# A change to a kernel

A Trainium2 kernel in raw Bass. Each change is traced through the code before it is run; then its result is given, and at the end why.

## The inputs

From the reference program:

~~~python
kernel_name = 'mk_adj_resnorm_d4_adj_r2_9ef161'
~~~

The reference program's inputs, by name, type and shape:

~~~text
x: float32 [64, 128, 384]
adj: float32 [64, 128, 128]
L0_gnn_W_left: float32 [384, 384]
L0_gnn_b_left: float32 [384]
L0_gnn_W_self: float32 [384, 384]
L0_gnn_b_self: float32 [384]
L0_gnn_W_right: float32 [384, 384]
L0_gnn_b_right: float32 [384]
L0_gnn_gamma: float32 [384]
L0_gnn_beta: float32 [384]
L1_gnn_Wq: float32 [384, 384]
L1_gnn_Wk: float32 [384, 384]
L1_gnn_Wv: float32 [384, 384]
L1_gnn_bv: float32 [384]
L1_gnn_Wo: float32 [384, 384]
L1_gnn_bo: float32 [384]
L2_gnn_W_left: float32 [2, 384, 384]
L2_gnn_W_right: float32 [2, 384, 384]
L2_gnn_W_lin: float32 [2, 384, 384]
L2_gnn_b_lin: float32 [2, 384]
L2_gnn_ln_a: float32 [2, 384]
L2_gnn_ln_b: float32 [2, 384]
L3_gnn_Wl: float32 [2, 384, 384]
L3_gnn_bl: float32 [2, 384]
L3_gnn_Ws: float32 [2, 384, 384]
L3_gnn_bs: float32 [2, 384]
L3_gnn_Wr: float32 [2, 384, 384]
L3_gnn_br: float32 [2, 384]
L3_gnn_ln_w: float32 [2, 384]
L3_gnn_ln_b: float32 [2, 384]
~~~

## The kernel

This version passes the check below. Parts that the changes do not touch are left out, as marked.

~~~python
import concourse.bass as bass
from concourse import mybir
from contextlib import ExitStack
from collections import namedtuple
G, N, D = 64, 128, 384
KT = D // 128
# ... lines 7 to 13 stand in the diff
BO = 2 * PAIRS
fp32 = mybir.dt.float32
fp32r = mybir.dt.float32r
ALU = mybir.AluOpType
# ... lines 18 to 22 left out
def is_live(K, c):
    return not isinstance(K, int) or 0 <= 2 * K + c < G
Programs = namedtuple("Programs", "sync tensor scalar gpsimd vector")
def part_by_part(body, following):
    return [(p, late) for pair in zip(body, following) for late, p in enumerate(pair)]
# ... lines 28 to 32 left out
def run(eng, bodies, orders=None):
# ... lines 34 to 36 left out
    orders = orders or [part_by_part] * (len(bodies) - 1)
    for body, following, order in zip(bodies, bodies[1:] + [()], orders + [head_at(0)]):
# ... lines 39 to 46 left out
        for c in range(2 * U):
            for part, late in shared:
                part(eng, *((0, c - HEAD_STEPS) if late else (LAST, c)))
def program(nc, x_in, adj_in, w_in, bias_in, gain_in, out, scratch):
    ctx = ExitStack()
    with ctx:
        core = Core(nc, ctx, x_in, adj_in, w_in, bias_in, gain_in)
        here, bank = core.arena, core.banks
        first = digcn_tiles(here.beside(), "first")
        beside_exps = here.beside()
        core.mats.append([weight_tiles(beside_exps, f"last{m}", N if m == 0 else 0) for m in range(3)])
        exps = exp_tiles(here, "exp")
# ... lines 59 to 72 stand in the diff
            def _(sp):
                setup_sync(core, sp)
                sp.dma_start(attn.bias_v[:, :], core.bias_in[3].unsqueeze(0).to_broadcast([128, D]))\
                    .then_inc(core.sem("bias_v"), 16)
                run(sp, [(s.sync,) for s in stages])
                for i in range(2):
                    sp.wait_ge(d5.sem(f"stored{i}"), d5.moved("stored", LAST, U - 2 + i, 2, 16))
# ... lines 80 to 86 stand in the diff
                setup_scalar(core, act)
                run(act, [s.scalar for s in stages], [head_at(0), head_at(2), part_by_part, head_at(0), part_by_part])
            @block.gpsimd
            def _(pool):
# ... lines 91 to 110 left out
WEIGHTS = [(0, 3), (3, 4), (7, 3), (10, 3), (13, 3), (16, 3)]
# ... lines 112 to 119 left out
class Core:
    def __init__(self, nc, ctx, x_in, adj_in, w_in, bias_in, gain_in):
        self.nc, self.ctx, self.sems, self.users = nc, ctx, {}, {}
# ... lines 123 to 125 left out
        sb = self.arena.tile
        self.ident = sb("ident", [128, 128])
        self.upper = sb("upper", [128, 128])
        self.lower = sb("lower", [128, 128])
        self.lowtri = sb("lowtri", [128, 128])
        self.pick = sb("pick", [128, NB], fp32r)
# ... lines 132 to 137 stand in the diff
        self.x = sb("x", [128, U, D])
        self.res = sb("res", [128, U, D])
        self.adj = sb("adj", [128, U, N])
        self.y = sb("y", [128, 2, D])
        self.o = sb("o", [128, 2, D])
        self.banks = [ctx.enter_context(nc.psum_tensor(f"bank{i}", [128, 512], fp32)) for i in range(8)]
    def scalar(self, k):
        return self.scalars[:, k:k + 1]
    def sem(self, name):
        if name not in self.sems:
            self.sems[name] = self.ctx.enter_context(self.nc.semaphore(name))
        return self.sems[name]
    def bias_product(self, pe, out, m):
        pe.matmul(out, self.pick[:, m:m + 1].to_broadcast([128, 128]), self.bias[:, :], start=True, stop=False)
    def pieces(self, n, m):
        return KT * (sum(w[1] for w in WEIGHTS[:n]) + m)
    def weights(self, n):
        return [[columns(t, w.margin) for t in (w.hi, w.lo)] for w in self.mats[n]]
    def load_weights(self, sp, n):
        first, count = WEIGHTS[n]
        for m in range(count):
            sp.dma_start(columns(self.mats[n][m].raw, self.mats[n][m].margin), self.w_in[first + m])\
                .then_inc(self.sem(f"w_loaded{m}"), 16)
    def split_hi(self, act, n, m, kt):
        w = self.mats[n][m]
        act.wait_ge(self.sem(f"w_loaded{m}"), 16 * sum(m < w[1] for w in WEIGHTS[:n + 1]))
        act.activation(columns(w.hi, w.margin)[:, kt], columns(w.raw, w.margin)[:, kt], ACT.Copy)\
            .then_inc(self.sem("w_hi"), 1)
    def split_lo(self, eng, n, m, kt):
        w = self.mats[n][m]
        hi, raw, lo = (columns(t, w.margin)[:, kt] for t in w[:3])
        eng.wait_ge(self.sem("w_hi"), self.pieces(n, m) + kt + 1)
        eng.tensor_tensor(lo, raw, hi.bitcast(fp32), ALU.subtract).then_inc(self.sem("w_lo"), 1)
    def next_split(self, eng, split, n, K, c):
        if n + 1 == len(WEIGHTS) or not isinstance(K, int):
# ... lines 173 to 179 left out
            if piece in range(0 if K == 0 else early, pieces):
                split(eng, n + 1, piece // KT, piece % KT)
    def weights_ready(self, pe, n):
# ... lines 183 to 189 stand in the diff
    sp.dma_start(core.gain[:, slots], core.gain_in[rows].unsqueeze(0).to_broadcast([128, rows.stop - rows.start, D]))\
        .then_inc(core.sem("gain_loaded"), 16)
def setup_gpsimd(core, pool):
    s = core.sem
    for t in (core.ident, core.upper, core.lower, core.lowtri):
        pool.memset(t[:, :], 0.0 if t is core.ident else 1.0).then_inc(s("consts"), 1)
    pool.wait_ge(s("consts"), 4)
    for t, op, fill in ((core.ident, ALU.not_equal, 1.0), (core.lowtri, ALU.is_ge, 0.0), (core.lower, ALU.is_gt, 0.0)):
        pool.affine_select(out=t[:, :], in_=t[:, :], compare_op=op, fill=fill, base=0,
                           pattern=[[-1, 128]], channel_multiplier=1).then_inc(s("consts"), 1)
    pool.affine_select(out=core.upper[:, :], in_=core.upper[:, :], compare_op=ALU.is_gt, fill=0.0, base=0,
                       pattern=[[1, 128]], channel_multiplier=-1).then_inc(s("consts"), 1)
# ... lines 202 to 208 stand in the diff
            core.split_hi(act, 0, m, kt)
def setup_vector(core, dve):
    dve.memset(core.bias_raw[:, :], 0.0).then_inc(core.sem("bias_clear"), 1)
    p = slice(LO_ROW, LO_ROW + NB)
    dve.wait_ge(core.sem("bias_hi"), 1)
    dve.tensor_tensor(core.bias[p], core.bias_raw[p], core.bias[p].bitcast(fp32), ALU.subtract)\
        .then_inc(core.sem("bias_ready"), 1)
# ... lines 216 to 221 stand in the diff
RINGS = {"d": {"x": ("xT32", 1), "adj": ("delta", 1), "res": ("y", 1)},
         "a": {"x": ("xT32", 1), "adj": ("a_parts", 4), "res": ("y", 1)},
         "e": {"x": ("xT32", 1), "adj": ("mask_r", 1), "res": ("y", 1)}}
COMMON = ("y", "bn2", "agg2", "veps2", "rstd2", "nmr2", "stored0", "stored1")
class Phase:
    def __init__(self, core, kind, prev, n, closing):
        self.core, self.kind, self.prev, self.n, self.closing, self.bases = core, kind, prev, n, closing, {}
# ... lines 229 to 231 left out
        for name in COMMON if closing else ("y", "stored0", "stored1"):
# ... lines 233 to 241 left out
    def sem(self, name):
        self.base(name)
        return self.core.sem(self.key(name))
    def upto(self, name, K, c, per=1, extra=0):
        if isinstance(K, int):
            c = min(c, G - 1 - 2 * K)
        count = K * (2 * per) + (self.base(name) + c + 1) * per + extra
        return max(count, 0) if isinstance(K, int) else count
    def pairs(self, name, K, c, per=1, extra=0):
        if isinstance(K, int):
# ... lines 252 to 257 left out
    def every(self, name, per=1):
        return self.sem(name), (self.base(name) + G) * per
    def every_pair(self, name, per=1):
        return self.sem(name), (self.base(name) + G) // 2 * per
    def follows(self, kind, K, c, at=0):
        return isinstance(K, int) and K == 0 and c == at and self.prev is not None and self.prev.kind == kind
    def slot_free(self, ring, K, c, slots=U):
        if isinstance(K, int) and 2 * K + c < slots and self.prev and self.prev.kind != self.kind:
            name, per = RINGS[self.prev.kind][ring]
            return self.prev.sem(name), self.prev.upto(name, LAST, c, per=per)
        name, per = RINGS[self.kind][ring]
        return self.sem(name), self.upto(name, K, c - slots, per=per)
# ... lines 270 to 278 left out
    def y_free(self, eng, K, c):
        if self.prev and isinstance(K, int) and K == 0 and 0 <= c < 2:
            if self.prev.closing:
# ... lines 282 to 284 left out
    def o_free(self, eng, K, c):
        if self.prev and isinstance(K, int) and K == 0 and 0 <= c < 2:
# ... lines 287 to 289 left out
def mm3(pe, out, lhs, rhs, first, last):
    pe.matmul(out, lhs[0], rhs[0], start=first, stop=False)
    pe.matmul(out, lhs[0], rhs[1], start=False, stop=False)
    return pe.matmul(out, lhs[1], rhs[0], start=False, stop=last)
def tile_of(dram, K, c):
    if isinstance(K, int):
# ... lines 296 to 303 left out
def place_blocks(core, sp, K, c):
    early = isinstance(K, int) and 2 * K + c < BLOCKED_FIRST
    placed = tile_of(core.adj_blocks, K, c).rearrange("(b i) (a j) -> a i b j", b=4, a=4)
    graph = tile_of(core.adj_in, K, c).rearrange("(a i) (b j) -> a i b j", a=4, b=4)
    for a in range(4):
        sp.dma_start(placed[a], graph[a]).then_inc(core.sem("blocked_first" if early else "blocked"), 16)
def blocks_placed(core, sp, K, c):
# ... lines 311 to 317 stand in the diff
    hL = [sb(f"hL{i}", [128, 2, D], fp32r) for i in "hl"]
    hR = [sb(f"hR{i}", [128, 2, D], fp32r) for i in "hl"]
    selfp = sb("selfp", [128, 2, D])
    delta = sb("delta", [128, 2, N])
    dscr = sb("dscr", [128, N])
    eT = sb("eT", [128, 2, N])
# ... lines 324 to 342 stand in the diff
        at = c % 2 * (N + D)
        return [t[:, :, at:at + N] for t in (core.mats[n][0].hi, core.mats[n][0].lo)]
    def xT_and_weight(c):
# ... lines 346 to 350 left out
    def left_of(c):
        at = N - c % 2 * N
        return bL[:, at:at + D]
    def sync(sp, K, c):
        result, event = (o, "o") if closing else (y, "y")
        if is_live(K, c - 4):
            sp.wait_ge(S(event), T(event, K, c - 4))
            sp.dma_start(tile_of(dst, K, c - 4), result[:, c % 2]).then_inc(S(f"stored{c % 2}"), 16)
        if is_live(K, c + 3):
# ... lines 360 to 362 left out
            load_blocks(sp, x[:, sl], x_src, K, c + 3, S(f"blocks{sl}"))
# ... lines 364 to 367 left out
        if n == 0 and isinstance(K, int) and K == 0 and c == 0:
            load_gains(core, sp, slice(0, BO), slice(0, BO))
            load_gains(core, sp, slice(BO, BO + 1), slice(10, 11))
        if isinstance(K, int) and K == 0 and c == 4 and n + 1 < len(WEIGHTS):
            if prev:
                sp.wait_ge(*prev.every("o"))
            core.load_weights(sp, n + 1)
        if closing and is_live(K, c + 1):
            sl = (c + 1) % U
# ... lines 377 to 394 stand in the diff
            pe.wait_ge(*prev.every_pair("g_lo", per=KT))
            pe.wait_ge(*prev.every("h_lo"))
        if ph.follows("e", K, c, at=1):
            pe.wait_ge(*prev.every("ea"))
        if is_live(K, c - 1):
            pe.wait_ge(S("delta"), T("delta", K, c - 1))
            pe.wait_ge(S("eT"), T("eT", K, c - 2))
            if n == 0 and isinstance(K, int) and K == LAST and c in (3, 4):
                pe.wait_ge(ph.next.sem("qk"), ph.next.upto("qk", 0, c - 3, per=2))
            pe.transpose(bE[:, 0:N], delta[:, (c - 1) % 2], core.ident[:, :]).then_inc(S("eT_ps"), 1)
    def projections(pe, K, c):
        if isinstance(K, int) and K == 0 and c == 0:
            core.weights_ready(pe, n)
        if is_live(K, c):
            pe.wait_ge(S("xT_lo"), T("xT_lo", K, c))
            pe.wait_ge(S("hL_lo"), T("hL_lo", K, c - 1))
            scores_and_left(pe, c).then_inc(S("hL_ps"), 1)
# ... lines 412 to 417 stand in the diff
    def context(pe, K, c):
        if is_live(K, c - 1):
# ... lines 420 to 428 stand in the diff
            turned_hi(act, K, c)
    def turned_hi(act, K, c):
        if is_live(K, c + 1):
            act.wait_ge(S("xT32"), T("xT32", K, c + 1))
            act.wait_ge(S("self_ps"), T("self_ps", K, c - 1))
            act.activation(xT(c + 1)[0], xT32[:, (c + 1) % 2], ACT.Copy).then_inc(S("xT_hi"), 1)
    def scalar_scores(act, K, c):
        core.next_split(act, core.split_hi, n, K, c)
        if is_live(K, c - 1):
            act.wait_ge(S("eT"), T("eT", K, c - 1))
            act.activation(eTs[0][:, :, :], eT[:, :, :], ACT.Copy).then_inc(S("eT_hi"), 1)
        if not ph.shared(c):
            turned_hi(act, K, c)
        if is_live(K, c):
            act.wait_ge(S("negmax"), T("negmax", K, c))
            act.activation(bE2[:, 0:N], scores_of(c), ACT.Exp, bias=col(c, NM), scale=temper,
                           accum_out=col(c, ES)).then_inc(S("exp"), 1)
            act.activation(hL[0][:, c % 2], left_of(c), ACT.Copy).then_inc(S("hL_hi"), 1)
    def scalar_inner(act, K, c):
        if is_live(K, c - 2):
            act.wait_ge(S("nmr"), T("nmr", K, c - 2))
            act.activation(t[:, (c - 2) % 2], z[:, (c - 2) % 2], ACT.Identity, bias=col(c - 2, NMR),
                           scale=col(c - 2, RSTD)).then_inc(S("t"), 1)
    def scalar_right(act, K, c):
# ... lines 453 to 458 stand in the diff
            act.wait_ge(S(f"stored{(c - 5) % 2}"), B("stored", K, c - 5, 2, 16))
            ph.o_free(act, K, c - 3)
            act.activation(o[:, (c - 3) % 2], y[:, (c - 3) % 2], ACT.Identity, bias=col(c - 3, NMR2),
                           scale=col(c - 3, RSTD2)).then_inc(S("o"), 1)
# ... lines 463 to 471 stand in the diff
    def turned_lo(pool, K, c):
        if is_live(K, c + 1):
            pool.wait_ge(S("xT_hi"), T("xT_hi", K, c + 1))
            pool.tensor_tensor(xT(c + 1)[1], xT32[:, (c + 1) % 2], xT(c + 1)[0].bitcast(fp32),
                               ALU.subtract).then_inc(S("xT_lo"), 1)
# ... lines 477 to 482 stand in the diff
    def gpsimd_inner(pool, K, c):
        if is_live(K, c - 2):
            pool.wait_ge(S("agg"), T("agg", K, c - 2))
            pool.tensor_tensor(col(c - 2, VE), col(c - 2, AG + 1), core.scalar(EPS_INNER), ALU.add).then_inc(S("veps"), 1)
# ... lines 487 to 491 left out
    def gpsimd_outer(pool, K, c):
        if is_live(K, c - 3) and closing:
            pool.wait_ge(S("agg2"), T("agg2", K, c - 3))
            pool.tensor_tensor(col(c - 3, VE2), col(c - 3, AG2 + 1), core.scalar(EPS_OUTER), ALU.add).then_inc(S("veps2"), 1)
            pool.wait_ge(S("veps2"), T("veps2", K, c - 3))
            pool.tensor_tensor(col(c - 3, RSTD2), col(c - 3, VE2), core.scalar(INV_SQRT), ALU.pow).then_inc(S("rstd2"), 1)
    def gpsimd_gain(pool, K, c):
        if is_live(K, c - 2):
# ... lines 500 to 502 left out
            pool.tensor_tensor(tt, tt, core.gain[:, gain], ALU.mult).then_inc(S("gained"), 1)
            pool.wait_ge(S("gained"), T("gained", K, c - 2))
            pool.tensor_tensor(tt, tt, core.gain[:, gain + 1], ALU.add).then_inc(S("shifted"), 1)
    def vector_masks(dve, K, c):
# ... lines 507 to 513 stand in the diff
            dve.wait_ge(S("ctx"), T("ctx", K, c - 2))
            dve.wait_ge(S("self"), T("self", K, c - 2))
            dve.scalar_tensor_tensor(z[:, (c - 2) % 2], bC[:, 0:D], col(c - 2, RI), selfp[:, (c - 2) % 2],
                                     op0=ALU.mult, op1=ALU.add).then_inc(S("z"), 1)
# ... lines 518 to 521 left out
        if is_live(K, c - 3):
            dve.wait_ge(S("shifted"), T("shifted", K, c - 3))
            ph.y_free(dve, K, c - 3)
            if closing:
                dve.wait_ge(S(f"residual{(c - 3) % U}"), B("residual", K, c - 3, U, 16))
                dve.scalar_tensor_tensor(y[:, (c - 3) % 2], t[:, (c - 3) % 2], 0.0, res[:, (c - 3) % U],
                                         op0=ALU.max, op1=ALU.add).then_inc(S("y"), 1)
# ... lines 529 to 533 left out
    def vector_scores(dve, K, c):
        if is_live(K, c):
# ... lines 536 to 538 left out
            dve.tensor_scalar(col(c, NM), col(c, MX), -temper, None, ALU.mult).then_inc(S("negmax"), 1)
    def vector_outer(dve, K, c):
        if is_live(K, c - 3) and closing:
# ... lines 542 to 544 left out
    def vector_delta(dve, K, c):
        if is_live(K, c):
# ... lines 547 to 549 left out
            dve.scalar_tensor_tensor(delta[:, c % 2], bE2[:, 0:N], 1.0, adj[:, c % U], op0=ALU.mult,
                                     op1=ALU.mult, accum_out=col(c, DS)).then_inc(S("delta"), 1)
    def vector_moments(dve, K, c):
        if is_live(K, c - 3) and closing:
            dve.bn_aggr(col(c - 3, AG2, 2), col(c - 3, ST2, 6)).then_inc(S("agg2"), 1)
    def vector_sum(dve, K, c):
        if is_live(K, c):
            dve.wait_ge(S("delta"), T("delta", K, c))
            dve.tensor_scalar(col(c, RS), col(c, ES), 1e-10, col(c, DS), ALU.mult, ALU.add).then_inc(S("rsum"), 1)
    def vector_factor(dve, K, c):
        if is_live(K, c - 2):
            dve.wait_ge(S("rstd"), T("rstd", K, c - 2))
            dve.tensor_scalar(col(c - 2, NMR), col(c - 2, AG), col(c - 2, RSTD), -1.0, ALU.mult, ALU.mult)\
                .then_inc(S("nmr"), 1)
    def vector_left(dve, K, c):
        if is_live(K, c):
            dve.wait_ge(S("rsum"), T("rsum", K, c))
            dve.reciprocal(col(c, RI), col(c, RS)).then_inc(S("rinv"), 1)
            dve.wait_ge(S("hL_hi"), T("hL_hi", K, c))
            dve.tensor_tensor(hL[1][:, c % 2], left_of(c), hL[0][:, c % 2].bitcast(fp32),
# ... lines 570 to 578 stand in the diff
            dve.tensor_scalar(col(c - 3, NMR2), col(c - 3, AG2), col(c - 3, RSTD2), -1.0, ALU.mult, ALU.mult)\
                .then_inc(S("nmr2"), 1)
    def vector_right(dve, K, c):
        if is_live(K, c):
            dve.wait_ge(S("hR_hi"), T("hR_hi", K, c))
            dve.tensor_tensor(hR[1][:, c % 2], bR[:, 0:D], hR[0][:, c % 2].bitcast(fp32),
                              ALU.subtract).then_inc(S("hR_lo"), 1)
        if is_live(K, c + 2):
# ... lines 587 to 595 stand in the diff
    return ph
ExpTiles = namedtuple("ExpTiles", "xT xT32 g h adjB adjT mask w ea eTs t sm")
def exp_tiles(arena, group):
    sb = lambda name, shape, dt=fp32: arena.tile(f"{name}_{group}", shape, dt)
    xT = [sb(f"xT{i}", [128, 2, KT, 2, N], fp32r) for i in "hl"]
    xT32 = sb("xT32", [128, 2, KT, N])
# ... lines 602 to 608 left out
    eTs = [sb(f"eT{i}", [128, 2, N], fp32r) for i in "hl"]
    t = sb("t", [128, 2, D])
    sm = sb("sm", [128, 2, 32])
    return ExpTiles(xT, xT32, g, h, adjB, adjT, mask, w, ea, eTs, t, sm)
def exp_gnn(core, prev, n, tiles_of, x_src, res_src, dst, gain, bias):
    closing = res_src is not None
    ph = Phase(core, "e", prev, n, closing)
    S, T, P2, B = ph.sem, ph.upto, ph.pairs, ph.moved
    temper = float(D) ** -0.5
    weights = core.weights(n)
    bG, bU, bH, bC = core.banks[0:3], (core.banks[3], core.banks[6]), core.banks[5], (core.banks[4], core.banks[7])
    x, res, adj, y, o = core.x, core.res, core.adj, core.y, core.o
    (xT, xT32, g, h, adjB, adjT, mask, w, ea, eTs, t, sm) = tiles_of
    ST, AG, RS, VE, SD, DEN, Q, NQ = 0, 6, 8, 9, 10, 11, 12, 13
    ST2, AG2, VE2, RSTD2, NMR2 = 16, 22, 24, 25, 26
    def col(c, i, w=1):
        return sm[:, c % 2, i:i + w]
    def xT_of(c):
        return [v[:, c // 2 % 2, :, c % 2] for v in xT]
    def tiles(bank):
# ... lines 629 to 635 left out
    def sync(sp, K, c):
# ... lines 637 to 656 left out
        if closing and is_live(K, c + 1):
            sl = (c + 1) % U
            sp.wait_ge(*ph.slot_free("res", K, c + 1))
            sp.dma_start(res[:, sl], tile_of(res_src, K, c + 1)).then_inc(S(f"residual{sl}"), 16)
        if is_live(K, c - 4):
            sp.wait_ge(S(event), T(event, K, c - 4))
            sp.dma_start(tile_of(dst, K, c - 4), result[:, c % 2]).then_inc(S(f"stored{c % 2}"), 16)
    def pair_product(pe, K, c, j):
        pe.wait_ge(S("g_lo"), P2("g_lo", K, c - 2, per=KT, extra=j - 2))
        for k in (2 * j, 2 * j + 1):
            cols = slice(k % KT * 128, (k % KT + 1) * 128)
            for kt in range(KT):
                last = mm3(pe, bG[j][:, k % 2 * 2 * N:(k % 2 + 1) * 2 * N],
# ... lines 670 to 672 left out
        last.then_inc(S("g_ps"), 1)
# ... lines 674 to 676 left out
    def context(pe, K, c):
# ... lines 678 to 681 left out
        if is_live(K, c - 2):
# ... lines 683 to 688 left out
            pe.matmul(bC[c % 2][:, 0:D + 2], el, hh, start=False, stop=True).then_inc(S("ctx"), 1)
    def ahead(pe, K, c):
        if isinstance(K, int) and K == 0 and c == -1:
            core.weights_ready(pe, n)
        if ph.follows("a", K, c, at=-1):
            pe.wait_ge(*prev.every("a_parts", per=HEADS // KT))
        if c % 2 == 1 and is_live(K, c + 1):
            first_chunk(pe, K, c + 1)
    def g_hi(act, K, c, j):
        if is_live(K, c):
            act.wait_ge(S("u_ps"), T("u_ps", K, c - 1))
            act.wait_ge(S("g_ps"), P2("g_ps", K, c, per=KT, extra=j - 2))
            act.activation(chunk(g[0], j), bG[j][:, :], ACT.Copy).then_inc(S("g_hi"), 1)
    def h_hi(act, K, c):
        if is_live(K, c):
            act.wait_ge(S("h_ps"), T("h_ps", K, c))
            act.activation(h[0][:, c % 2, 0:D], bH[:, 0:D], ACT.Copy).then_inc(S("h_hi"), 1)
    def products(pe, K, c):
        ahead(pe, K, c)
        if ph.follows("a", K, c, at=1):
            pe.wait_ge(*prev.every("eT_parts", per=KT))
# ... lines 710 to 712 left out
        if is_live(K, c):
            xh, xl = xT_of(c)
            if ph.follows("a", K, c):
                pe.wait_ge(*prev.every("eT_parts", per=KT))
            pe.wait_ge(S("h_lo"), T("h_lo", K, c - 1))
            core.bias_product(pe, bH[:, 0:D], bias)
            for kt in range(KT):
                last = mm3(pe, bH[:, 0:D], [xh[:, kt], xl[:, kt]], [w[:, kt] for w in weights[2]],
                           False, kt == KT - 1)
            last.then_inc(S("h_ps"), 1)
            pe.wait_ge(S("g_lo"), P2("g_lo", K, c, per=KT))
            pe.wait_ge(S("ea"), T("ea", K, c - 2))
            for kt in range(KT):
                last = mm3(pe, bU[c % 2][:, 0:2 * N].rearrange("p (a b) -> p a b", a=2), [xh[:, kt], xl[:, kt]],
                           [v[:, kt::KT, c % 2] for v in g], kt == 0, kt == KT - 1)
            last.then_inc(S("u_ps"), 1)
    def turned_hi(act, K, c):
        if is_live(K, c + 3):
            act.wait_ge(S("xT32"), T("xT32", K, c + 3))
            act.wait_ge(S("u_ps"), T("u_ps", K, c - 1))
            act.activation(xT_of(c + 3)[0], xT32[:, (c + 3) % 2], ACT.Copy).then_inc(S("xT_hi"), 1)
# ... lines 734 to 736 left out
    def scalar_products(act, K, c):
        if c % 2 == 0:
            g_hi(act, K, c, 1)
        if is_live(K, c - 1):
            act.wait_ge(S("u"), T("u", K, c - 1))
            act.activation(e_of(c - 1), u_of(c - 1), ACT.Exp, scale=temper).then_inc(S("exp"), 1)
# ... lines 743 to 746 left out
        if is_live(K, c - 1):
            act.wait_ge(S("ea"), T("ea", K, c - 1))
            act.activation(eTs[0][:, (c - 1) % 2], ea[:, :], ACT.Copy).then_inc(S("eT_hi"), 1)
# ... lines 750 to 758 left out
    def scalar_outer(act, K, c):
        if is_live(K, c - 3) and closing:
# ... lines 761 to 763 left out
            act.activation(o[:, (c - 3) % 2], y[:, (c - 3) % 2], ACT.Identity, bias=col(c - 3, NMR2),
                           scale=col(c - 3, RSTD2)).then_inc(S("o"), 1)
# ... lines 766 to 770 left out
    def weights_lo(pool, K, c):
        if is_live(K, c - 1):
            pool.wait_ge(S("eT_hi"), T("eT_hi", K, c - 1))
            pool.tensor_tensor(eTs[1][:, (c - 1) % 2], ea[:, :], eTs[0][:, (c - 1) % 2].bitcast(fp32), ALU.subtract).then_inc(S("eT_lo"), 1)
    def deviation(pool, K, c):
        if is_live(K, c - 2):
            pool.wait_ge(S("agg"), T("agg", K, c - 2))
            pool.tensor_tensor(col(c, SD), col(c, AG + 1), core.scalar(SQRT), ALU.pow).then_inc(S("sigma"), 1)
    def gpsimd_masks(pool, K, c):
        if is_live(K, c):
            pool.wait_ge(S(f"adjacency{c % U}"), B("adjacency", K, c, U, 16))
            pool.wait_ge(S("w"), T("w", K, c - 2))
            pool.tensor_tensor(mask[:, c % 2, 1], adj[:, c % U], core.upper[:, :], ALU.mult).then_inc(S("mask_r"), 1)
            pool.wait_ge(S("adjT"), T("adjT", K, c))
            pool.tensor_tensor(mask[:, c % 2, 0], adjT[:, c % 2], core.lowtri[:, :], ALU.mult).then_inc(S("mask_l"), 1)
# ... lines 786 to 791 left out
    def gpsimd_outer(pool, K, c):
        if is_live(K, c - 3) and closing:
            pool.wait_ge(S("agg2"), T("agg2", K, c - 3))
            pool.tensor_tensor(col(c - 3, VE2), col(c - 3, AG2 + 1), core.scalar(EPS_OUTER), ALU.add).then_inc(S("veps2"), 1)
            pool.wait_ge(S("veps2"), T("veps2", K, c - 3))
            pool.tensor_tensor(col(c - 3, RSTD2), col(c - 3, VE2), core.scalar(INV_SQRT), ALU.pow).then_inc(S("rstd2"), 1)
    def gpsimd_gain(pool, K, c):
        if is_live(K, c - 2):
            pool.wait_ge(S("t"), T("t", K, c - 2))
            tt = t[:, c % 2]
            pool.tensor_tensor(tt, tt, core.gain[:, gain], ALU.mult).then_inc(S("gained"), 1)
            pool.wait_ge(S("gained"), T("gained", K, c - 2))
            pool.tensor_tensor(tt, tt, core.gain[:, gain + 1], ALU.add).then_inc(S("shifted"), 1)
    def masked(dve, K, c):
        if is_live(K, c - 1):
# ... lines 807 to 809 left out
            dve.tensor_tensor(ea[:, :], e_of(c - 1), adjT[:, (c - 1) % 2], ALU.mult).then_inc(S("ea"), 1)
    def ctx_stats(dve, K, c):
        if is_live(K, c - 2):
            dve.wait_ge(S("ctx"), T("ctx", K, c - 2))
            dve.bn_stats(col(c, ST, 6), bC[c % 2][:, 0:D]).then_inc(S("bn"), 1)
    def ctx_moments(dve, K, c):
        if is_live(K, c - 2):
            dve.wait_ge(S("bn"), T("bn", K, c - 2))
            dve.tensor_scalar(col(c, RS), bC[c % 2][:, D:D + 1], 1e-10, 1e-3, ALU.add, ALU.mult).then_inc(S("rsum"), 1)
            dve.bn_aggr(col(c, AG, 2), col(c, ST, 6)).then_inc(S("agg"), 1)
    def g_lo(dve, K, c, j):
        dve.wait_ge(S("g_hi"), P2("g_hi", K, c, per=KT, extra=j - 2))
        dve.tensor_tensor(chunk(g[1], j), bG[j][:, :], chunk(g[0], j).bitcast(fp32),
                          ALU.subtract).then_inc(S("g_lo"), 1)
    def vector_scores(dve, K, c):
        if ph.follows("a", K, c, at=-HEAD_STEPS):
            dve.memset(h[0][:, :, D:D + 2].bitcast(fp32), 1.0).then_inc(core.sem("ones_columns"), 1)
        if is_live(K, c - 1):
# ... lines 828 to 830 left out
            dve.tensor_tensor(w[:, :], bU[(c - 1) % 2][:, N:2 * N], mask[:, (c - 1) % 2, 1], ALU.mult).then_inc(S("w_right"), 1)
            dve.tensor_tensor(left, left, mask[:, (c - 1) % 2, 0], ALU.mult).then_inc(S("w"), 1)
            dve.wait_ge(S("w_right"), T("w_right", K, c - 1))
            dve.wait_ge(S("w"), T("w", K, c - 1))
            dve.tensor_tensor(u_of(c - 1), left, w[:, :], ALU.add).then_inc(S("u"), 1)
# ... lines 836 to 842 left out
    def vector_result(dve, K, c):
        if is_live(K, c - 3):
            dve.wait_ge(S("shifted"), T("shifted", K, c - 3))
            ph.y_free(dve, K, c - 3)
            if closing:
                dve.wait_ge(S(f"residual{(c - 3) % U}"), B("residual", K, c - 3, U, 16))
                dve.scalar_tensor_tensor(y[:, (c - 3) % 2], t[:, (c - 3) % 2], 0.0, res[:, (c - 3) % U],
                                         op0=ALU.max, op1=ALU.add).then_inc(S("y"), 1)
# ... lines 851 to 879 left out
    def vector_linear(dve, K, c):
        if is_live(K, c):
            dve.wait_ge(S("h_hi"), T("h_hi", K, c))
            dve.tensor_tensor(h[1][:, c % 2, 0:D], bH[:, 0:D], h[0][:, c % 2, 0:D].bitcast(fp32),
                              ALU.subtract).then_inc(S("h_lo"), 1)
# ... lines 885 to 891 left out
    def vector_turned(dve, K, c):
# ... lines 893 to 896 left out
        if is_live(K, c + 4):
            dve.wait_ge(S(f"blocks{c % U}"), B("blocks", K, c + 4, U, 64))
            dve.wait_ge(S("xT_lo"), T("xT_lo", K, c + 2))
            dve.transpose(xT32[:, c % 2].rearrange("p a b -> p (a b)"), x[:, c % U]).then_inc(S("xT32"), 1)
# ... lines 901 to 908 left out
def attention_tiles(arena, group):
    sb = lambda name, shape, dt=fp32: arena.tile(f"{name}_{group}", shape, dt)
    xT = [sb(f"xT{i}", [128, 2, KT, 2, N], fp32r) for i in "hl"]
    xT32 = sb("xT32", [128, 2, KT, N])
# ... lines 913 to 916 left out
    eT = sb("eT", [128, HEADS, N])
    oT = [sb(f"oT{i}", [128, KT, N], fp32r) for i in "hl"]
    hs = sb("hs", [128, 2, 6, HEADS])
    sm = sb("sm", [128, 2, 16])
    bias_v = sb("bias_v", [128, D])
    return AttentionTiles(xT, xT32, qk, v, a, e, eT, oT, hs, sm, bias_v)
def attention(core, prev, n, tiles_of, src, dst):
    ph = Phase(core, "a", prev, n, True)
    S, T, B = ph.sem, ph.upto, ph.moved
    scale = float(D) ** -0.5
    R = 128 // HEAD
    weights = core.weights(n)
    banks = core.banks
# ... lines 930 to 932 left out
    (xT, xT32, qk, v, a, e, eT, oT, hs, sm, bias_v) = tiles_of
    NM, SUM, ES, RI, EX, RK = range(6)
    ST2, AG2, VE2, RSTD2, NMR2 = 0, 6, 8, 9, 10
    def col(c, i, w=1):
        return sm[:, c % 2, i:i + w]
    def xT_of(c):
        return [t[:, c // 2 % 2, :, c % 2] for t in xT]
    def tiles(bank):
# ... lines 941 to 946 left out
    def sync(sp, K, c):
# ... lines 948 to 963 left out
        if is_live(K, c - 4):
            sp.wait_ge(S("o"), T("o", K, c - 4))
            sp.dma_start(tile_of(dst, K, c - 4), o[:, c % 2]).then_inc(S(f"stored{c % 2}"), 16)
        if is_live(K, c):
            place_blocks(core, sp, K, c)
    def scores(pe, K, c):
        pe.wait_ge(S("qk"), T("qk", K, c + 1, per=2))
        pe.wait_ge(S("a_parts"), T("a_parts", K, c - 1, per=R))
        for ct in range(KT):
            for r in range(R):
                rows = slice(r * HEAD, (r + 1) * HEAD)
                last = pe.matmul(banks[r][:, ct * N:(ct + 1) * N], qk[rows, c // 2 % 2, ct, c % 2],
                                 qk[rows, c // 2 % 2, KT + ct, c % 2], start=True, stop=True)
        last.then_inc(S("scores"), 1)
    def output_product(pe, K, c):
        pe.wait_ge(S("oT_lo"), T("oT_lo", K, c))
        pe.wait_ge(S("y"), T("y", K, c - 1))
        for kt in range(KT):
            last = mm3(pe, bY[:, 0:D], [t[:, kt] for t in oT], [w[:, kt] for w in weights[3]],
                       kt == 0, kt == KT - 1)
        last.then_inc(S("y_ps"), 1)
    def transpose_weights(pe, K, c, thirds):
        for b in thirds:
            pe.wait_ge(S("norm_parts"), T("norm_parts", K, c, per=R, extra=b - 2))
# ... lines 988 to 991 left out
            for i in range(4):
                last = pe.transpose(eT_banks[b][:, i * N:(i + 1) * N], e[:, c % 2, 4 * b + i], core.ident[:, :])
            last.then_inc(S("eT_ps_parts"), 1)
    def half_qk(pe, K, c):
        pe.wait_ge(S("xT_lo"), T("xT_lo", K, later(c)))
        if isinstance(K, int) and K == 0 and 0 <= c < 3:
            pe.wait_ge(prev.sem("eT"), prev.upto("eT", LAST, c + 1))
        pe.wait_ge(S("qk"), T("qk", K, c - 1, per=2))
        for k in range(KT):
# ... lines 1001 to 1003 left out
            for kt in range(KT):
                last = mm3(pe, banks[k // 2][:, k % 2 * 2 * N:(k % 2 + 1) * 2 * N],
# ... lines 1006 to 1010 left out
    def values(pe, K, c):
# ... lines 1012 to 1015 left out
        for kt in range(KT):
            last = mm3(pe, bV[:, 0:D], [t[:, kt] for t in xT_of(c)], [w[:, kt] for w in weights[2]],
                       kt == 0, kt == KT - 1)
        last.then_inc(S("v_ps"), 1)
    def weighted_values(pe, K, c):
        pe.wait_ge(S("eT_parts"), T("eT_parts", K, c, per=KT))
        pe.wait_ge(S("v"), T("v", K, c))
        for ct in range(KT):
            for r in range(R):
                head = R * ct + r
                last = pe.matmul(bOT[r * HEAD:(r + 1) * HEAD, ct * N:(ct + 1) * N],
# ... lines 1027 to 1029 left out
    def first(pe, K, c):
# ... lines 1031 to 1054 left out
    def closing(pe, K, c):
# ... lines 1056 to 1059 left out
    def exp_part(act, K, c, r):
        act.wait_ge(S("max_parts"), T("max_parts", K, c, per=R, extra=r - 3))
        for i in range(KT * r, KT * (r + 1)):
            last = act.activation(e[:, c % 2, i], a[:, i], ACT.Exp, bias=hs[:, c % 2, NM, i:i + 1],
                                  accum_out=hs[:, c % 2, ES, i:i + 1])
# ... lines 1065 to 1145 left out
    def logits(dve, K, c, r):
        part = slice(KT * r, KT * (r + 1))
        for ct in range(KT):
            i = KT * r + ct
            last = dve.scalar_tensor_tensor(a[:, i], banks[r][:, ct * N:(ct + 1) * N], scale, adj[:, c % U],
# ... lines 1151 to 1203 left out
def kernel(**inputs):
# ... lines 1205 to 1230 left out
    scratch = [nc.dram_tensor(f"scratch{k}", (G, N, D), _mybir.dt.float32, kind="Internal").ap() for k in range(5)]
# ... lines 1232 to 1234 left out
~~~

## The check

Each version is built for the chip and then run in the instruction-level simulator with its race detector on. The run must end, and the outputs must be finite and agree with the reference within bounds. A version can fail by a data race, a semaphore race, a deadlock, NaN or inf, wrong values, a read of memory that it has not written, or a refusal by the build. The simulator fills memory that was never written with NaN and refuses most reads of bytes that still belong to an earlier tile.

## Change 1, to the kernel above

~~~diff
--- before.py
+++ after.py
@@ -7,7 +7,9 @@
 U = 4
 HEADS, HEAD = 12, 32
 NB = 13
+AGAIN_ROW = 13
 LO_ROW = 32
+BIAS_ROWS = LO_ROW + NB
 HEAD_STEPS = 4
 PROLOGUE = 12
 PAIRS = 3
@@ -59,14 +61,16 @@
         attn = attention_tiles(here.beside(), "attn")
         last = digcn_tiles(here.beside(), "last")
         core.bias_raw = here.beside().tile("bias_raw", [128, D])
-        d0 = digcn(core, None, 0, first, x_in, x_in, scratch[0], bias=0, gain=0, closing=True,
+        d0 = digcn(core, None, 0, first, x_in, x_in, scratch[0], bias=0, sums=core.sums[0], gain=0, closing=True,
                    banks=(bank[7], bank[1], bank[3], bank[2], bank[5], bank[4]))
         a1 = attention(core, d0, 1, attn, scratch[0], scratch[1])
         e2 = exp_gnn(core, a1, 2, exps, scratch[1], None, scratch[2], gain=2, bias=5)
         e3 = exp_gnn(core, e2, 3, exps, scratch[2], scratch[1], scratch[3], gain=4, bias=6)
         late = (bank[0], bank[3], bank[1], bank[2], bank[5], bank[6])
-        d4 = digcn(core, e3, 4, last, scratch[3], None, scratch[4], bias=7, gain=0, closing=False, banks=late)
-        d5 = digcn(core, d4, 5, last, scratch[4], scratch[3], out, bias=10, gain=2, closing=True, banks=late)
+        d4 = digcn(core, e3, 4, last, scratch[3], None, scratch[4], bias=7, sums=core.sums[1], gain=0,
+                    closing=False, banks=late)
+        d5 = digcn(core, d4, 5, last, scratch[4], scratch[3], out, bias=10, sums=core.sums[2], gain=2,
+                    closing=True, banks=late)
         stages = [s.programs for s in (d0, a1, e2, e3, d4, d5)]
         with nc.Block() as block:
             @block.sync
@@ -80,7 +84,7 @@
             @block.tensor
             def _(pe):
                 pe.wait_ge(core.sem("consts"), 8 + len(SCALARS))
-                pe.wait_ge(core.sem("bias_ready"), 2)
+                pe.wait_ge(core.sem("bias_ready"), 3 + len(core.sums))
                 run(pe, [s.tensor for s in stages])
             @block.scalar
             def _(act):
@@ -132,6 +136,8 @@
         self.scalars = sb("scalars", [128, len(SCALARS)])
         self.bias = sb("bias", [128, D], fp32r)
         self.gain = sb("gain", [128, BO + 1, D])
+        self.sums = [sb(f"sums{i}", [128, BIAS_ROWS], fp32r) for i in range(3)]
+        self.turn = sb("turn", [128, N], fp32r)
         even = [weight_tiles(self.arena, f"even{m}", N if m == 0 else 0) for m in range(3)]
         odd = [weight_tiles(self.arena, f"odd{m}", 0) for m in range(4)]
         self.mats = [even, odd, even, odd, even]
@@ -183,7 +189,7 @@
         pe.wait_ge(self.sem("w_lo"), self.pieces(n + 1, 0))
 def setup_sync(core, sp):
     sp.wait_ge(core.sem("bias_clear"), 1)
-    for p in (0, LO_ROW):
+    for p in (0, AGAIN_ROW, LO_ROW):
         sp.dma_start(core.bias_raw[p:p + NB], core.bias_in).then_inc(core.sem("bias_loaded"), 16)
     core.load_weights(sp, 0)
 def load_gains(core, sp, slots, rows):
@@ -202,7 +208,7 @@
     for k, value in enumerate(SCALARS):
         pool.memset(core.scalars[:, k:k + 1], value).then_inc(s("consts"), 1)
 def setup_scalar(core, act):
-    act.wait_ge(core.sem("bias_loaded"), 2 * 16)
+    act.wait_ge(core.sem("bias_loaded"), 3 * 16)
     act.activation(core.bias[:, :], core.bias_raw[:, :], ACT.Copy).then_inc(core.sem("bias_hi"), 1)
     for m in range(WEIGHTS[0][1]):
         for kt in range(KT):
@@ -216,6 +222,9 @@
     dve.wait_ge(core.sem("consts"), 8 + len(SCALARS))
     dve.tensor_tensor(core.pick[:, :], core.ident[:, 0:NB], core.ident[:, LO_ROW:LO_ROW + NB], ALU.add)\
         .then_inc(core.sem("bias_ready"), 1)
+    dve.tensor_scalar(core.turn[:, :], core.ident[:, :], 1.0, None, ALU.mult).then_inc(core.sem("bias_ready"), 1)
+    for sums in core.sums:
+        dve.tensor_scalar(sums[:, :], core.ident[:, 0:BIAS_ROWS], 0.0, None, ALU.mult).then_inc(core.sem("bias_ready"), 1)
     for m in range(WEIGHTS[0][1]):
         for kt in range(KT):
             core.split_lo(dve, 0, m, kt)
@@ -311,7 +320,7 @@
     if isinstance(K, int) and K == 0 and c in (0, BLOCKED_FIRST - 4):
         first = c == 0
         sp.wait_ge(core.sem("blocked_first" if first else "blocked"), 64 * (BLOCKED_FIRST if first else G - BLOCKED_FIRST))
-DigcnTiles = namedtuple("DigcnTiles", "xT32 hL hR selfp delta dscr eT eTs z t sm")
+DigcnTiles = namedtuple("DigcnTiles", "xT32 hL hR selfp delta dscr eT eTs z t sm sumsT")
 def digcn_tiles(arena, group):
     sb = lambda name, shape, dt=fp32: arena.tile(f"{name}_{group}", shape, dt)
     xT32 = sb("xT32", [128, 2, KT, N])
@@ -324,19 +333,22 @@
     eTs = [sb(f"eT{i}", [128, 2, N], fp32r) for i in "hl"]
     z = sb("z", [128, 2, D])
     t = sb("t", [128, 2, D])
-    sm = sb("sm", [128, 2, 32])
-    return DigcnTiles(xT32, hL, hR, selfp, delta, dscr, eT, eTs, z, t, sm)
-def digcn(core, prev, n, tiles, x_src, res_src, dst, bias, gain, closing, banks):
+    sm = sb("sm", [128, 2, 36])
+    sumsT = sb("sumsT", [128, N], fp32r)
+    return DigcnTiles(xT32, hL, hR, selfp, delta, dscr, eT, eTs, z, t, sm, sumsT)
+def digcn(core, prev, n, tiles, x_src, res_src, dst, bias, sums, gain, closing, banks):
     ph = Phase(core, "d", prev, n, closing)
     S, T, B = ph.sem, ph.upto, ph.moved
     temper = float(D) ** -0.5
     weights = core.weights(n)
     bE2, bE, bL, bR, bH, bC = banks
     x, res, adj, y, o = core.x, core.res, core.adj, core.y, core.o
-    (xT32, hL, hR, selfp, delta, dscr, eT, eTs, z, t, sm) = tiles
+    (xT32, hL, hR, selfp, delta, dscr, eT, eTs, z, t, sm, sumsT) = tiles
     MX, NM, ES, DS, RS, RI, DG = range(7)
+    PART = 7
     ST, AG, VE, RSTD, NMR = 8, 14, 16, 17, 18
     ST2, AG2, VE2, RSTD2, NMR2 = 20, 26, 28, 29, 30
+    SL, SD, SR = 32, 33, 34
     def col(c, i, w=1):
         return sm[:, c % 2, i:i + w]
     def xT(c):
@@ -377,18 +389,14 @@
             sp.wait_ge(*ph.slot_free("res", K, c + 1))
             sp.dma_start(res[:, sl], tile_of(res_src, K, c + 1)).then_inc(S(f"residual{sl}"), 16)
     def project(pe, bank, m, c):
-        core.bias_product(pe, bank[:, 0:D], bias + m)
         for kt in range(KT):
             last = mm3(pe, bank[:, 0:D], [v[:, kt] for v in xT(c)],
-                       [w[:, kt] for w in weights[m]], False, kt == KT - 1)
+                       [w[:, kt] for w in weights[m]], kt == 0, kt == KT - 1)
         return last
     def scores_and_left(pe, c):
         for kt in range(KT):
             last = mm3(pe, bL[:, 0:N + D], [v[:, kt] for v in xT(c)], [v[:, kt] for v in xT_and_weight(c)],
                        kt == 0, kt == KT - 1)
-            if kt == 0:
-                pe.matmul(left_of(c), core.pick[:, bias:bias + 1].to_broadcast([128, 128]), core.bias[:, :],
-                          start=False, stop=False)
         return last
     def turned(pe, K, c):
         if ph.follows("e", K, c):
@@ -412,6 +420,12 @@
         if is_live(K, c):
             pe.wait_ge(S("hR_lo"), T("hR_lo", K, c - 1))
             project(pe, bR, 2, c).then_inc(S("hR_ps"), 1)
+        if is_live(K, c - 1):
+            pe.wait_ge(S("sums_lo"), T("sums_lo", K, c - 1))
+            pe.wait_ge(S("sumsT"), T("sumsT", K, c - 2))
+            pe.wait_ge(S("z"), T("z", K, c - 2))
+            pe.matmul(bC[0:BIAS_ROWS, 3 * N:4 * N], sums[:, :], core.turn[:, :], start=True, stop=True)\
+                .then_inc(S("sums_ps"), 1)
         if is_live(K, c):
             pe.wait_ge(S("self"), T("self", K, c - 1))
             project(pe, bH, 1, c).then_inc(S("self_ps"), 1)
@@ -420,9 +434,10 @@
             pe.wait_ge(S("eT_lo"), T("eT_lo", K, c - 1))
             pe.wait_ge(S("hL_lo"), T("hL_lo", K, c - 1))
             pe.wait_ge(S("hR_lo"), T("hR_lo", K, c - 1))
-            pe.wait_ge(S("z"), T("z", K, c - 2))
+            pe.wait_ge(S("sumsT"), T("sumsT", K, c - 1))
             mm3(pe, bC[:, 0:D], [v[:, 0] for v in eTs], [v[:, (c - 1) % 2] for v in hL], True, False)
-            mm3(pe, bC[:, 0:D], [v[:, 1] for v in eTs], [v[:, (c - 1) % 2] for v in hR], False, True)\
+            mm3(pe, bC[:, 0:D], [v[:, 1] for v in eTs], [v[:, (c - 1) % 2] for v in hR], False, False)
+            pe.matmul(bC[:, 0:D], sumsT[0:BIAS_ROWS, :], core.bias[0:BIAS_ROWS, :], start=False, stop=True)\
                 .then_inc(S("ctx"), 1)
     def scalar_head(act, K, c):
         if ph.shared(c):
@@ -453,6 +468,13 @@
         if is_live(K, c):
             act.wait_ge(S("hR_ps"), T("hR_ps", K, c))
             act.activation(hR[0][:, c % 2], bR[:, 0:D], ACT.Copy).then_inc(S("hR_hi"), 1)
+        if is_live(K, c - 1):
+            act.wait_ge(S("sums_ps"), T("sums_ps", K, c - 1))
+            act.wait_ge(S("ctx"), T("ctx", K, c - 2))
+            act.activation(sumsT[0:BIAS_ROWS, :], bC[0:BIAS_ROWS, 3 * N:4 * N], ACT.Copy).then_inc(S("sumsT"), 1)
+        if is_live(K, c):
+            act.wait_ge(S("diag"), T("diag", K, c, per=2, extra=-1))
+            act.activation(col(c, DG), col(c, SD), ACT.Copy, scale=col(c, RI)).then_inc(S("row_sums"), 1)
     def scalar_outer(act, K, c):
         if is_live(K, c - 3) and closing:
             act.wait_ge(S("nmr2"), T("nmr2", K, c - 3))
@@ -463,9 +485,21 @@
     def scalar_self(act, K, c):
         if is_live(K, c):
             act.wait_ge(S("self_ps"), T("self_ps", K, c))
-            act.wait_ge(S("diag"), T("diag", K, c))
+            act.wait_ge(S("row_sums"), T("row_sums", K, c, per=3, extra=-2))
             act.wait_ge(S("z"), T("z", K, c - 2))
             act.activation(selfp[:, c % 2], bH[:, 0:D], ACT.Copy, scale=col(c, DG)).then_inc(S("self"), 1)
+    def scalar_sums(act, K, c):
+        if is_live(K, c):
+            act.activation(col(c, PART), col(c, SD), ACT.Identity, bias=col(c, DS), scale=-1.0).then_inc(S("row_sums"), 1)
+            act.wait_ge(S("row_sums"), T("row_sums", K, c, per=3, extra=-1))
+            act.wait_ge(S("diag"), T("diag", K, c, per=2))
+            act.activation(col(c, SL), col(c, SR), ACT.Identity, bias=col(c, PART), scale=-1.0).then_inc(S("row_sums"), 1)
+            act.wait_ge(S("row_sums"), T("row_sums", K, c, per=3))
+            act.wait_ge(S("sums_ps"), T("sums_ps", K, c - 1))
+            if isinstance(K, int) and K == 0 and c == 0 and n == 0:
+                act.wait_ge(core.sem("bias_ready"), 3 + len(core.sums))
+            for row in (bias, LO_ROW + bias):
+                act.activation(sums[:, row:row + 3], col(c, SL, 3), ACT.Copy).then_inc(S("sums_hi"), 1)
     def gpsimd_head(pool, K, c):
         if ph.shared(c):
             turned_lo(pool, K, c)
@@ -477,6 +511,9 @@
     def gpsimd_weights(pool, K, c):
         core.next_split(pool, core.split_lo, n, K, c)
         if is_live(K, c - 1):
+            pool.wait_ge(S("sums_hi"), T("sums_hi", K, c - 1, per=2))
+            pool.tensor_tensor(sums[:, AGAIN_ROW + bias:AGAIN_ROW + bias + 3], col(c - 1, SL, 3),
+                               sums[:, bias:bias + 3].bitcast(fp32), ALU.subtract).then_inc(S("sums_lo"), 1)
             pool.wait_ge(S("eT_hi"), T("eT_hi", K, c - 1))
             pool.tensor_tensor(eTs[1][:, :, :], eT[:, :, :], eTs[0][:, :, :].bitcast(fp32),
                                ALU.subtract).then_inc(S("eT_lo"), 1)
@@ -507,7 +544,7 @@
         if is_live(K, c - 1):
             dve.wait_ge(S("eT_ps"), T("eT_ps", K, c - 1))
             dve.wait_ge(S("eT_lo"), T("eT_lo", K, c - 2))
-            dve.tensor_tensor(eT[:, 0], bE[:, 0:N], core.lower[:, :], ALU.mult).then_inc(S("eT_u"), 1)
+            dve.tensor_tensor(eT[:, 0], bE[:, 0:N], core.lower[:, :], ALU.mult)
             dve.tensor_tensor(eT[:, 1], bE[:, 0:N], core.upper[:, :], ALU.mult).then_inc(S("eT"), 1)
     def vector_inner(dve, K, c):
         if is_live(K, c - 2):
@@ -570,9 +607,8 @@
                               ALU.subtract).then_inc(S("hL_lo"), 1)
         if is_live(K, c):
             dve.wait_ge(S("rinv"), T("rinv", K, c))
-            dve.tensor_tensor_reduce(out=dscr[:, :], in0=delta[:, c % 2], in1=core.ident[:, :],
-                                     scale=col(c, RI), scalar=0.0, op0=ALU.mult, op1=ALU.add,
-                                     accum_out=col(c, DG)).then_inc(S("diag"), 1)
+            dve.scalar_tensor_tensor(dscr[:, :], delta[:, c % 2], 1.0, core.ident[:, :], op0=ALU.mult,
+                                     op1=ALU.mult, accum_out=col(c, SD)).then_inc(S("diag"), 1)
     def vector_outer_factor(dve, K, c):
         if is_live(K, c - 3) and closing:
             dve.wait_ge(S("rstd2"), T("rstd2", K, c - 3))
@@ -587,9 +623,13 @@
             dve.wait_ge(S(f"blocks{(c + 2) % U}"), B("blocks", K, c + 2, U, 64))
             dve.wait_ge(S("xT_lo"), T("xT_lo", K, c))
             dve.transpose(xT32[:, c % 2].rearrange("p a b -> p (a b)"), x[:, (c + 2) % U]).then_inc(S("xT32"), 1)
+        if is_live(K, c):
+            dve.wait_ge(S("diag"), T("diag", K, c, per=2, extra=-1))
+            dve.scalar_tensor_tensor(dscr[:, :], delta[:, c % 2], 1.0, core.lower[:, :], op0=ALU.mult,
+                                     op1=ALU.mult, accum_out=col(c, SR)).then_inc(S("diag"), 1)
     ph.programs = Programs(
         sync, (turned, projections, context),
-        (scalar_head, scalar_scores, scalar_inner, scalar_right, scalar_outer, scalar_self),
+        (scalar_head, scalar_scores, scalar_inner, scalar_right, scalar_outer, scalar_self, scalar_sums),
         (gpsimd_head, gpsimd_weights, gpsimd_inner, gpsimd_turned, gpsimd_outer, gpsimd_gain),
         (vector_masks, vector_inner, vector_scores, vector_outer, vector_delta, vector_moments, vector_sum, vector_factor,
          vector_left, vector_outer_factor, vector_right))
~~~

### Trace

1. Hunks in order.
 - Constants `AGAIN_ROW` 13 and `BIAS_ROWS` 45.
 - `sums=` is passed to d0, d4 and d5.
 - The PE wait on `bias_ready` becomes 6.
 - New tiles are three `sums` [128,45] and `turn` [128,128].
 - A third bias DMA is added, with the `bias_loaded` wait at 48.
 - DVE setup initialises `turn` and `sums`.
 - `sumsT` is added, `sm` grows to 36 columns, and the columns PART 7 and SL/SD/SR 32..34 are named.
 - Bias products are dropped from left, right and self.
 - PE gains a sums matmul into `bC[0:45, 384:512]`, and a bias matmul closes the context group.
 - ACT gains the `sumsT` copy, DG, and `scalar_sums`. Pool gains `sums_lo`.
 - `eT_u` is removed. `diag` is incremented twice per graph.

2. Setup. `bias_raw` is cleared, then rows 0..12, 13..25 and 32..44 are loaded: three DMAs, 48. The row groups do not overlap. ACT copies all of it to fp32r, and DVE rewrites rows 32..44 with the low part. Rows 26..31 are zero. `bias_ready` counts low part 1, `pick` 1, `turn` 1, `sums` 3, which is 6 = 3+3. The remaining `bias_product` users select rows m and 32+m through `pick`, so rows 13..25 do not reach them.

3. Algebra. `eT[:,0]` is delta transposed times `lower`; as stationary operand it gives delta·upper against hL. `eT[:,1]` gives delta·lower against hR. SR is the row sum of delta·lower, SD the diagonal, and SL = DS−SD−SR. Rows bias, bias+1, bias+2 belong to left, self, right, matching `project(pe, bH, 1, c)` and `project(pe, bR, 2, c)`. z multiplies bC by RI, so SD·b1 becomes DG·b1, the term that self lost. The products are hi·hi (rows 0+), lo·hi (13+) and hi·lo (32+). For bias 10 the columns are 10..12, 23..25, 42..44, inside 45. Values agree.

4. Columns. ST occupies 8..13, so PART 7 is free. `ST2..NMR2` end at 30, and SL..SR at 34 is below 36.

5. PSUM group. The sums matmul uses `start=True` and clears bits in bank bC, quadrants 0 and 1. Is a context group open then? Context(c-1) closed with `stop=True` before projections(c) on the same queue, and TensorE matmuls complete in program order. Context(c) begins with `start=True`, which clears bits but not data, and its last matmul accumulates over 0:384. Closed.

6. Bank collisions on bC (the Trainium skill's PSUM page: bank × quadrant, even at disjoint columns). Steady c=5: the sums matmul for 4 waits `z` of 3, so DVE has finished reading. ACT reads after `sums_ps` of 4. The context matmuls wait `sumsT` of 4, so ACT is done. DVE reads after `ctx`. All pairs are ordered.

7. Reuse of `sums` and `sumsT`. ACT rewrites `sums` for c after `sums_ps` of c-1, and PE had waited `sums_lo` of c-1, so Pool's read is finished too. For d0, c=0, the explicit `bias_ready` wait of 6 covers the DVE initialisation. d4 and d5 come after that wait on ACT. Pool writes the low columns only after both `sums_hi` increments, 2(c+1). `sumsT` is rewritten after `ctx` of c-2, the last reader. d5's first trip waits base values, which include d4's last graph.

8. Reuse of `sm`, slot c%2. DVE writes DS and SD for c after waiting `ctx` of c-2 in `vector_inner`. That ctx follows `sumsT`, `sums_ps` and `sums_lo` of c-2, hence ACT's copies and Pool's read. ACT's SL write follows its own wait for `ctx` of c-2. `dscr`: the second reduction waits the first. The next graph's first follows `hL_hi` of c, issued on ACT after its full `diag` wait for c-1. Closed.

9. ACT read-after-write. DG: `row_sums` 3c+1 before `scalar_self`. PART: 3c+2 before the SL operation. SL: 3c+3 before the copies. `diag` is 2c+1 before SD is read and 2c+2 before SR. ACT issues all the increments of `row_sums`, so no threshold can be met by another source.

10. `eT_u` removed. No printed line waits on it. `eT` comes from the later DVE operation; the Trainium skill's engine page describes the VectorE queue as strict FIFO, and the ACT and Pool readers already relied on `eT` alone.

11. Steady cycle check at step c. PE sums(c-1) needs `sums_lo`, from Pool at c, which needs `sums_hi`, from ACT at c-1. It also needs `z` of c-2, from DVE `vector_inner` at c, which needs `ctx` and `self` of c-2, both completed through step c-1. ACT `scalar_right` needs `sums_ps`(c-1), and that matmul precedes the self projection. DVE `vector_left` needs `hL_hi` from ACT's earlier part, and `vector_right` needs `hR_hi`, issued before ACT's new waits. ACT's final `diag` wait is met by `vector_right`, which needs `xT_lo` of c, already used by this step's projection. No cycle.

12. First and last trips. At K=0, c=0 the `sums_ps` target is 0 for d0. At LAST, c=4, the sums matmul for graph 63 uses `sums_hi` made at c=3 and `z` of 62. In d4→d5, where scalar runs part by part, both tuples have seven parts, so nothing is dropped. PE runs d4's sums matmul and then d5's left product; the matmul's own waits ask for nothing from d5's ACT.

13. Changes of kind. Scalar uses `head_at(0)` for d0→a1 and e3→d4, and that function's body is left out. Could ACT, if it runs d4's whole step 0 before e3's step 4, now wait for the second `diag` while DVE sits in an e3 part that needs ACT's `exp` of graph 63? That requires DVE to interleave part by part with `masked` in its last two parts. DVE's run call and e's part list are left out. ACT already waited on `diag` from the ninth of eleven DVE parts there, so only two positions differ. No printed line shows the cycle, and none excludes it. In d0→a1, PE context(4) already depended on ACT's d0 `eT_hi`; the new waits in projections(4) on `z` and `sums_lo` sit one PE part earlier, also with hidden neighbours.

14. Bank 6 for d4. e3 uses it as a bU bank. The first sums matmul is at c=1, after `turned` at c=1 waits `prev.every("ea")`, the same wait that covered the old first context write.

15. Legality. The sums output is 45 partitions × 128 fp32 at column 384, ending exactly at 512. The contraction over 45 rows reads `sumsT[0:45]`, fully written. Pool touches only SBUF. Each DVE reduction has SBUF inputs starting at partition 0. Added storage is about 3.2 KiB per partition at most; the arena total cannot be formed.

16. Weighing. Algebra, counts and hazards close. The riskiest new access is ACT's read of `bC[0:BIAS_ROWS, 3 * N:4 * N]` beside DVE's z read, closed by `pe.wait_ge(S("z"), T("z", K, c - 2))` before the sums matmul. The residual risk is a deadlock at a stage change, where the ordering lines are left out. The forecast is a pass.

Verdict before the run: it passes the check (chance of passing: 72 in 100).

### Result

The version passed the check. It also gave the right result on a Trainium2 chip.

## Why change 1 passed

A near version failed with a data race:

~~~text
PsumBankConflict: PSUM bank conflict (core 0): PE WRITE(bank1) and the earlier DVE READ(bank1) both use PSUM bank 1, partitions 0-31, and nothing orders them: the earlier instruction is DVE instruction #30 and engine PE is only synchronized with DVE instructions through #28.
Prior Instruction I-16257 : DVE TensorTensor out=[dt.float32@eT_first_95_set+128:[[256, 128], [1, 128]]] in=[dt.float32@bank1_set:[[512, 128], [1, 128]], dt.float32@upper_50_set:[[128, 128], [1, 128]]] op=AluOpType.mult  update:S[d_eT]++1
[cut]
~~~

From that version to this one:

~~~diff
--- before.py
+++ after.py
@@ -424,5 +424,6 @@
             pe.wait_ge(S("sums_lo"), T("sums_lo", K, c - 1))
             pe.wait_ge(S("sumsT"), T("sumsT", K, c - 2))
-            pe.matmul(bE[0:BIAS_ROWS, 3 * N:4 * N], sums[:, :], core.turn[:, :], start=True, stop=True)\
+            pe.wait_ge(S("z"), T("z", K, c - 2))
+            pe.matmul(bC[0:BIAS_ROWS, 3 * N:4 * N], sums[:, :], core.turn[:, :], start=True, stop=True)\
                 .then_inc(S("sums_ps"), 1)
         if is_live(K, c):
@@ -434,8 +435,7 @@
             pe.wait_ge(S("hL_lo"), T("hL_lo", K, c - 1))
             pe.wait_ge(S("hR_lo"), T("hR_lo", K, c - 1))
-            pe.wait_ge(S("z"), T("z", K, c - 2))
+            pe.wait_ge(S("sumsT"), T("sumsT", K, c - 1))
             mm3(pe, bC[:, 0:D], [v[:, 0] for v in eTs], [v[:, (c - 1) % 2] for v in hL], True, False)
             mm3(pe, bC[:, 0:D], [v[:, 1] for v in eTs], [v[:, (c - 1) % 2] for v in hR], False, False)
-            pe.wait_ge(S("sumsT"), T("sumsT", K, c - 1))
             pe.matmul(bC[:, 0:D], sumsT[0:BIAS_ROWS, :], core.bias[0:BIAS_ROWS, :], start=False, stop=True)\
                 .then_inc(S("ctx"), 1)
@@ -472,5 +472,5 @@
             act.wait_ge(S("sums_ps"), T("sums_ps", K, c - 1))
             act.wait_ge(S("ctx"), T("ctx", K, c - 2))
-            act.activation(sumsT[0:BIAS_ROWS, :], bE[0:BIAS_ROWS, 3 * N:4 * N], ACT.Copy).then_inc(S("sumsT"), 1)
+            act.activation(sumsT[0:BIAS_ROWS, :], bC[0:BIAS_ROWS, 3 * N:4 * N], ACT.Copy).then_inc(S("sumsT"), 1)
         if is_live(K, c):
             act.wait_ge(S("diag"), T("diag", K, c, per=2, extra=-1))
~~~

The easiest break is the new PE write of `sums` products into a PSUM bank that other engines read. In this version it goes to `bC[0:BIAS_ROWS, 3 * N:4 * N]`. The previous DVE reader of that bank is the `z` operation, and `pe.wait_ge(S("z"), T("z", K, c - 2))` now stands before the sums matmul. ACT's read of the product is finished before the context matmuls write `bC`, because the `sumsT` wait for `c - 1` precedes both `mm3` calls.

The near version wrote into `bE`, which is `bank[1]` for `d0`. Its waits there were `sums_lo` of `c - 1` and `sumsT` of `c - 2`. Neither implies that DVE had finished multiplying `bE[:, 0:N]` by `core.upper` for graph `c - 1`. The message names exactly that DVE read, with update `S[d_eT]++1`, against a PE write to bank1, with PE synchronized only through #28 while the read is #30. The PE instruction is not named, but the other PE write of `bE`, the transpose, waits for `eT` of `c - 2`, the read before it, which leaves the sums matmul.

The deciding rule comes from the message and the Trainium skill's PSUM page: accesses by two engines to one bank and quadrant must be ordered, even at disjoint columns.

The trace in hindsight. The forecast was right, and step 6 decided it: `z` before the sums matmul, `sumsT` before the context matmuls, `ctx` before DVE's read. Step 16 named ACT's read of the same product and the line that the near version lacked before the sums matmul. Step 15 is too high in its number, though it holds as a bound: "about 3.2 KiB per partition at most". The printed shapes give 540 bytes for the three `sums`, 512 for `turn`, and 544 for each of two digcn sets (512 for `sumsT`, 32 for `sm`), 2,140 bytes in all. Steps 13 and 14 rested partly on left-out lines, namely the `head_at` order and e3's use of its banks. The pass settles step 13's deadlock doubt and step 15's open arena total for this build.

To carry over. When a new matmul borrows spare columns of a PSUM bank, list every other engine's last access, read or write, to that bank in the quadrants the matmul writes, at any columns, and find a PE wait before the matmul that covers each one; then check that the read of the new product is ordered against the bank's next matmul.
